# A change to a kernel

A Trainium2 kernel in raw Bass. Each change is traced through the code before it is run; then its result is given, and at the end why.

## The inputs

The reference program's inputs, by name, type and shape:

~~~text
x: float32 [8, 256, 512]
ctx_2048: float32 [8, 256, 512]
L0_attn_Wq: float32 [512, 2048]
L0_attn_Wk: float32 [512, 512]
L0_attn_Wv: float32 [512, 512]
L0_attn_Wo: float32 [2048, 512]
L0_attn_bo: float32 [512]
L0_xattn_ssm_kernel: float32 [32, 512]
L0_xattn_D: float32 [32]
L0_ffn_w_gate_up: float32 [4096, 512]
L0_ffn_w_proj: float32 [512, 2048]
~~~

## The kernel

This version passes the check below. Parts that the changes do not touch are left out, as marked.

~~~python
from contextlib import ExitStack
import concourse.bass as bass
import numpy as np
from concourse import mybir
F32 = mybir.dt.float32
F16 = mybir.dt.float16
BF16 = mybir.dt.bfloat16
I32 = mybir.dt.int32
ALU = mybir.AluOpType
ACT = mybir.ActivationFunctionType
AX_X = mybir.AxisListType.X
ABSMAX = bass.bass_isa.ReduceOp.absmax
P = 128
B, S, D = 8, 256, 512
TT = S // P
DB = D // P
NH, NG, DH = 32, 8, 64
REP = NH // NG
QT, KT = NH // 2, NG // 2
KV = NG * DH
CB = NH * DH // P
CAUSAL = S + P
HM, HD = 32, 8
ND = HD // 2 + 1
WRAP = HD + ND - 1
LB = D // P
HID = 4 * D
HB = HID // P
GROUP = 64
WQT = (2 * HID * D + D * HID) // (P * 512) // B
GUT = 2 * HID // P // B
LN_EPS = 1e-5
RMS_EPS = float(np.finfo(np.float32).eps)
ACT_SCALE = 2.0 ** 8
W_TOP = 2.0 ** 13
V_DOWN = 2.0 ** -17
SQ = 32
CAP = 30.0
SLOPES = [float(np.float32(2.0) ** np.float32(-(h + 1) * 8.0 / NH)) for h in range(NH)]
def decoder_layer(nc, x, ctx_pairs, wq, wk, wv, wo, bo, kern, dcoef, w_gu, w_p, rope_cos, rope_sin, dist, ident, head_rows, out):
    x2_d = nc.dram_tensor("x2_scratch", (B * S, D), F32).ap()
    kpad_d = nc.dram_tensor("kernel_padded", (HM, P + D), F32).ap()
    guq_d = nc.dram_tensor("gate_up_ternary", (2 * HID, D), BF16).ap()
    pq_d = nc.dram_tensor("proj_ternary", (D, HID), BF16).ap()
    x_t = x.rearrange("b (i p) d -> b p i d", p=P)
    x2_t = x2_d.rearrange("(b i p) d -> b p i d", i=TT, p=P)
    out_t = out.rearrange("b (i p) d -> b p i d", p=P)
    gu_t = w_gu.rearrange("(b i p) d -> b p i d", i=GUT, p=P)
    p_t = w_p.rearrange("(r p) (b d) -> b p r d", p=P, b=B)
    guq_t = guq_d.rearrange("(b i p) d -> b p i d", i=GUT, p=P)
    pq_t = pq_d.rearrange("(r p) (b d) -> b p r d", p=P, b=B)
    with ExitStack() as stack:
        def sem(name):
            return stack.enter_context(nc.semaphore(name))
        def sb_in(where):
            return lambda name, shape, dt=F32: where.enter_context(nc.sbuf_tensor(name, shape, dt))
        sb = sb_in(stack)
        bank = stack.enter_context(nc.psum_tensor("bank", [P, 8, 512], F32))
        ident_s = sb("ident_s", [P, P])
        ln_stats = sb("ln_stats", [P, TT, 6])
        ln_mv = sb("ln_mv", [P, TT, 2])
        ln_var = sb("ln_var", [P, TT])
        ln_rstd = sb("ln_rstd", [P, TT])
        ln2_stats = sb("ln2_stats", [P, B * TT, 6])
        ln2_mv = sb("ln2_mv", [P, B * TT, 2])
        ln2_var = sb("ln2_var", [P, B * TT])
        ln2_rstd = sb("ln2_rstd", [P, B * TT])
        exponent = sb("exponent", [P, 1])
        with ExitStack() as p1:
            sb1 = sb_in(p1)
            w_hi = sb1("w_hi", [P, DB, NH * DH + 2 * KV], F16)
            w_lo = sb1("w_lo", [P, DB, NH * DH + 2 * KV], F16)
            hT_hi = sb1("hT_hi", [P, DB, S], F16)
            hT_lo = sb1("hT_lo", [P, DB, S], F16)
            xin = sb1("xin", [P, TT, D])
            wo_hi = sb1("wo_hi", [P, CB, D], F16)
            wo_lo = sb1("wo_lo", [P, CB, D], F16)
            region_a = sb1("region_a", [P, 8192])
            region_b = sb1("region_b", [P, 8192])
            region_c = sb1("region_c", [P, 3 * REP * CAUSAL])
            xres = sb1("xres", [P, TT, D])
            cos_q = sb1("cos_q", [P, S])
            sin_q = sb1("sin_q", [P, S])
            cos_k = sb1("cos_k", [P, S])
            sin_k = sb1("sin_k", [P, S])
            dist_s = sb1("dist_s", [P, CAUSAL])
            bo_s = sb1("bo_s", [P, D])
            head_rows_s = sb1("head_rows_s", [P, 2])
            rsum = sb1("rsum", [P, 2 * S])
            rinv = sb1("rinv", [P, 2 * S // SQ])
            ctx32 = sb1("ctx32", [P, 2, 2, S])
            wffn = sb1("wffn", [P, WQT, 512])
            w_bf = sb1("w_bf", [P, WQT, 512], BF16)
            gsum = sb1("gsum", [P, WQT, 512 // GROUP])
            gscale = sb1("gscale", [P, WQT, 512 // GROUP], BF16)
            gthr = sb1("gthr", [P, WQT, 512 // GROUP])
            ghalf = sb1("ghalf", [P, WQT, 512 // GROUP])
            wmax = sb1("wmax", [P, 4])
            wtop = sb1("wtop", [P, 4])
            wpow = sb1("wpow", [P, 4])
            winv = sb1("winv", [P, 4])
            wscale = sb1("wscale", [P, 4])
            undo_q = sb1("undo_q", [P, 1])
            undo_k = sb1("undo_k", [P, 1])
            undo_o = sb1("undo_o", [P, 1])
            dcol = sb1("dcol", [HM, 1])
        with ExitStack() as p2:
            sb2 = sb_in(p2)
            x2r = sb2("x2r", [P, B * TT, D])
            hbuf = sb2("hbuf", [P, TT, D])
            toep = sb2("toep", [P, 2, D])
            cpair = sb2("cpair", [P, 2, LB * B, WRAP])
            kv = sb2("kv", [P, 2, LB * B, ND * HD])
            outT = sb2("outT", [P, LB, B, HM, HD])
            guT = sb2("guT", [P, DB, 2 * HID], BF16)
            pT = sb2("pT", [P, HB, D], BF16)
            with ExitStack() as p2a:
                sb2a = sb_in(p2a)
                qT = sb2a("qT", [P, LB, B, HM, WRAP])
                prod = sb2a("prod", [P, LB * B, HD, HD])
            with ExitStack() as p3:
                sb3 = sb_in(p3)
                stage = sb3("stage", [P, LB, S])
                h3_hi = sb3("h3_hi", [P, 2, DB, S], F16)
                h3_lo = sb3("h3_lo", [P, 2, DB, S], F16)
                silu = sb3("silu", [P, 2, 2 * S])
                hid = sb3("hid", [P, 2, HB, S])
                square = toep
                sqsum = sb3("sqsum", [P, 2, 2 * S])
                sumT = sb3("sumT", [P, S])
                mean = sb3("mean", [P, S // SQ])
                rms = sb3("rms", [P, S // SQ])
                rmsT = sb3("rmsT", [P, S])
                hn_hi = sb3("hn_hi", [P, HB, S], F16)
                hn_lo = sb3("hn_lo", [P, HB, S], F16)
                ones = sb3("ones", [P, P])
        wq_raw = region_a[:].rearrange("p (k n) -> p k n", k=DB)
        wo_raw = region_b[:].rearrange("p (k n) -> p k n", k=CB)
        wk_raw = region_c[:, 0:DB * KV].rearrange("p (k n) -> p k n", k=DB)
        wv_raw = region_c[:, DB * KV:2 * DB * KV].rearrange("p (k n) -> p k n", k=DB)
        qT1 = region_a[:, 0:QT * S].rearrange("p (j s) -> p j s", j=QT)
        kz = region_a[:, QT * S:QT * S + NG * S].rearrange("p (t v s) -> p t v s", t=KT, v=2)
        v1 = region_b[:, 0:2048].rearrange("p (i g c) -> p i g c", i=TT, g=NG)
        parts = region_b[:, 2048:4096].rearrange("p (n m t s) -> p n m t s", n=2, m=2, t=2)
        ctx_hi = region_b[:, 4096:6144].bitcast(F16).rearrange("p (c s) -> p c s", c=CB)
        ctx_lo = region_b[:, 6144:8192].bitcast(F16).rearrange("p (c s) -> p c s", c=CB)
        sc = region_c[:].rearrange("p (n h c) -> p n h c", n=3, h=REP)
        kpad = w_bf[0:HM].rearrange("p t n -> p (t n)").bitcast(F32)[:, 0:P + D]
        wffn_q = wffn[:].bitcast(BF16)
        W_ORDER = [(wk_raw, NH * DH, KV, w_hi, w_lo), (wv_raw, NH * DH + KV, KV, w_hi, w_lo),
                   (wq_raw, 0, NH * DH, w_hi, w_lo), (wo_raw, 0, D, wo_hi, wo_lo)]
        I_K, I_V, I_Q, I_O = range(4)
        consts_in = sem("consts_in")
        kern_in = sem("kern_in")
        w_in = [sem(f"w_in{n}") for n in range(4)]
        xin_in = sem("xin_in")
        xres_in = sem("xres_in")
        wffn_in = sem("wffn_in")
        wmax_done = sem("wmax_done")
        wtop_done = sem("wtop_done")
        wscale_step = sem("wscale_step")
        w_hi_done = sem("w_hi_done")
        w_lo_done = sem("w_lo_done")
        tables_done = sem("tables_done")
        kpad_step = sem("kpad_step")
        kpad_stored = sem("kpad_stored")
        fills = sem("fills")
        ln_step = sem("ln_step")
        var_done = sem("var_done")
        rstd_done = sem("rstd_done")
        ln_done = sem("ln_done")
        t_filled = sem("t_filled")
        hT_hi_done = sem("hT_hi_done")
        hT_lo_done = sem("hT_lo_done")
        k_filled = sem("k_filled")
        v_filled = sem("v_filled")
        q_filled = sem("q_filled")
        k_parts = sem("k_parts")
        k_summed = sem("k_summed")
        k_ready = sem("k_ready")
        v_ready = sem("v_ready")
# ... lines 182 to 204 left out
        quant_step = sem("quant_step")
        quant_done = sem("quant_done")
        quant_stored = sem("quant_stored")
        x2r_in = sem("x2r_in")
        tern_in = sem("tern_in")
# ... lines 210 to 212 left out
        qT_done = sem("qT_done")
        toep_in = [sem(f"toep_in{p}") for p in range(2)]
        kv_ready = sem("kv_ready")
        y_filled = sem("y_filled")
        y_free = sem("y_free")
# ... lines 218 to 242 left out
        N_CONST = 6
        QUANT_STORES = 16 * (1 + WQT - GUT)
        STEPS = NG + 2
        PREP_AT, TURN_AT = 3, 5
        ROUND_AT, GROUPS_AT = 5, 6
        LATE = 2
        passed = sem("passed")
        def wait_apart(eng, signal, value):
            eng.wait_ge(signal, value)
            eng.sem_inc(passed, 1)
        block = stack.enter_context(nc.Block())
        @block.sync
        def _(sp):
            def load_x(b):
                sp.dma_start(xin[:], x_t[b]).then_inc(xin_in, 16)
            def load_residual(b):
                sp.dma_start(xres[:], x_t[b]).then_inc(xres_in, 16)
            def load_ffn(b):
                sp.dma_start(wffn[:, 0:GUT, :], gu_t[b]).then_inc(wffn_in, 16)
                sp.dma_start(wffn[:, GUT:WQT, :].rearrange("p a (c d) -> p (a c) d", d=S), p_t[b]).then_inc(wffn_in, 16)
            def store_ffn(b):
                sp.wait_ge(quant_done, WQT * (b + 1))
                sp.dma_start(guq_t[b], wffn_q[:, 0:GUT, 0:512]).then_inc(quant_stored, 16)
                for t in range(WQT - GUT):
                    sp.dma_start(pq_t[b, :, 2 * t:2 * t + 2, :],
                                 wffn_q[:, GUT + t, 0:512].rearrange("p (c d) -> p c d", d=S)).then_inc(quant_stored, 16)
            def store_x2(b):
                sp.wait_ge(x2_ready, TT * (b + 1))
                sp.dma_start(x2_t[b], xres[:]).then_inc(x2_stored, 16)
# ... lines 272 to 289 left out
            def load_head(h, p):
                src = bass.AP(kpad_d.tensor, h * (P + D) + 1, [[1, P], [1, D]])
                sp.dma_start(toep[:, p, :], src).then_inc(toep_in[p], 16)
                sp.dma_start(cpair[:, p], ctx_pairs[h]).then_inc(toep_in[p], 16)
            def turn_over(b):
                store_x2(b - 1)
                sp.wait_ge(x2_stored, 16 * b)
                load_residual(b)
                store_ffn(b - 1)
                sp.wait_ge(quant_stored, QUANT_STORES * b)
                load_ffn(b)
            sp.wait_ge(t_filled, TT)
# ... lines 302 to 312 left out
            store_ffn(B - 1)
            sp.wait_ge(quant_stored, QUANT_STORES * B)
            sp.wait_ge(h2_done, 1)
            sp.dma_start_transpose(guT[:], guq_d).then_inc(tern_in, 16)
            sp.wait_ge(tern_in, 16)
            sp.dma_start_transpose(pT[:], pq_d).then_inc(tern_in, 16)
            with sp.Fori(0, HM // 2 - 1) as hp:
                for p in range(2):
                    sp.wait_ge(y_filled, 2 * hp + p + 1)
                    load_head(2 * hp + p + 2, p)
            with sp.Fori(0, B) as b:
                sp.wait_ge(y_done, TT * (b + 1))
                sp.dma_start(out_t[b], x2r[:, bass.ds(TT * b, TT), :]).then_inc(out_stored, 16)
            sp.wait_ge(out_stored, 16 * B)
        @block.tensor
        def _(pe):
            def split_product(dst, pairs, first, last):
                n = len(pairs)
                for k, ((lh, ll), (rh, rl)) in enumerate(pairs):
                    pe.matmul(dst, lh, rh, start=first and k == 0, stop=False)
                    pe.matmul(dst, lh, rl, start=False, stop=False)
                    mm = pe.matmul(dst, ll, rh, start=False, stop=last and k == n - 1)
                return mm
            def turn(b, i):
                pe.wait_ge(ln_done, TT * b + i + 1)
                for k in range(DB):
                    mm = pe.transpose(bank[:, i, k * P:(k + 1) * P], xin[:, i, k * P:(k + 1) * P], ident_s[:])
                mm.then_inc(t_filled, 1)
            def feature_tile(dst, col):
                return split_product(dst, [((w_hi[:, k, col:col + P], w_lo[:, k, col:col + P]), (hT_hi[:, k, :], hT_lo[:, k, :]))
                                           for k in range(DB)], True, True)
            def project_keys(b):
                pe.wait_ge(hT_lo_done, TT * (b + 1))
                for u in range(2):
                    for t in range(2):
                        mm = feature_tile(bank[:, u, t * S:(t + 1) * S], NH * DH + (2 * u + t) * P)
                    mm.then_inc(k_filled, 1)
            def project_queries(b, units):
                for u in units:
                    if u < 2:
                        pe.wait_ge(k_parts, 2 * b + u + 1)
                    else:
                        pe.wait_ge(q_parts, NG * b + u - 1)
                    for t in range(2):
                        mm = feature_tile(bank[:, u % 2, t * S:(t + 1) * S], (2 * u + t) * P)
                    mm.then_inc(q_filled, 1)
            def project_values(b):
                for i in range(TT):
                    pe.wait_ge(q_parts, NG * (b + 1) - 1 + i)
                    mm = split_product(bank[:, i, :],
                                       [((hT_hi[:, k, i * P:(i + 1) * P], hT_lo[:, k, i * P:(i + 1) * P]),
                                         (w_hi[:, k, NH * DH + KV:], w_lo[:, k, NH * DH + KV:])) for k in range(DB)],
                                       True, True)
                    mm.then_inc(v_filled, 1)
# ... lines 367 to 378 left out
            def values(b, g):
                pe.wait_ge(masked, NG * b + g + 1)
                pe.wait_ge(v_ready, TT * (b + 1))
                pe.wait_ge(pv_free, (NG + 1) * b + g + 1)
                n = g % 3
                for o in range(2):
                    dst = bank[:, 6 + o, :].rearrange("p (h s) -> p h s", h=2)
                    pe.matmul(dst, v1[:, 0, g, :], sc[:, n, o:REP:2, 0:S], start=True, stop=False)
                    mm = pe.matmul(dst[:, :, P:S], v1[:, 1, g, :], sc[:, n, o:REP:2, S:CAUSAL], start=False, stop=True)
                    mm.then_inc(pv_filled, 1)
            def output(b, i):
                if i == 0:
                    pe.wait_ge(ctx_lo_done, NG * (b + 1))
                    pe.wait_ge(pv_free, (NG + 1) * b + NG + 1)
                cols = slice(i * P, (i + 1) * P)
                mm = split_product(bank[:, 6 + i, :],
                                   [((ctx_hi[:, c, cols], ctx_lo[:, c, cols]), (wo_hi[:, c, :], wo_lo[:, c, :]))
                                    for c in range(CB)], True, True)
                mm.then_inc(wo_filled, 1)
            def attend(b, first=False, last=False):
                for step in range(STEPS):
                    if step < NG:
                        scores(b, step)
                    if step < TT and not first:
                        output(b - 1, step)
                    if step == NG and not last:
                        project_keys(b + 1)
                    if step == NG + 1 and not last:
                        project_queries(b + 1, range(0, 2))
                    if step >= 2:
                        values(b, step - 2)
                    if step == TURN_AT and not last:
                        for i in range(TT):
                            turn(b + 1, i)
                if not last:
                    project_queries(b + 1, range(2, NG))
                    project_values(b + 1)
# ... lines 416 to 430 left out
            def convolve(h, p):
                pe.wait_ge(kv_ready, h + 1)
                for l in range(LB):
                    dst = bank[:, 4 * p + l, :].rearrange("p (b c) -> p b c", c=HD * HD)[:, :, 0:ND * HD]
                    for m in range(l + 1):
                        d = l - m
                        mm = pe.matmul(dst, toep[:, p, d * P:(d + 1) * P], kv[:, p, m * B:(m + 1) * B, :],
                                       start=(m == 0), stop=(m == l))
                mm.then_inc(y_filled, 1)
# ... lines 440 to 448 left out
            with pe.Fori(1, HM // 2) as hp:
                for p in range(2):
                    pe.wait_ge(y_free, 2 * hp + p - 1)
                    convolve(2 * hp + p, p)
            def turn_out(b):
                pe.wait_ge(staged, b + 1)
                for i in range(TT):
                    for k in range(LB):
                        mm = pe.transpose(bank[:, 6 + i, k * P:(k + 1) * P], stage[:, k, i * P:(i + 1) * P], ident_s[:])
                    mm.then_inc(to_filled, 1)
            def turn_h3(b):
                for i in range(TT):
                    pe.wait_ge(h3_done, TT * b + i + 1)
                    for k in range(DB):
                        mm = pe.transpose(bank[:, 6 + i, k * P:(k + 1) * P], hbuf[:, i, k * P:(k + 1) * P], ident_s[:])
                    mm.then_inc(t3_filled, 1)
            def up(b, p, n, guarded):
                if n == 0:
                    pe.wait_ge(h3_lo_done, TT * (b + 1))
                if guarded:
                    pe.wait_ge(hid_done, HB // 2 * b + n - 1)
                for half in range(2):
                    for t in range(2):
# ... lines 472 to 477 left out
            def sum_squares(b, p, guarded):
                pe.wait_ge(sqsum_done, HB // 2 * (b + 1))
                if guarded:
                    pe.wait_ge(y_done, TT * b)
                for t in range(2):
                    mm = pe.matmul(bank[:, 4, 0:S], ones[:], sqsum[:, p, t * S:(t + 1) * S], start=(t == 0), stop=(t == 1))
                mm.then_inc(sum_filled, 1)
            def down(b):
                for c in range(HB):
                    if c % 4 == 0:
                        pe.wait_ge(hn_lo_done, 4 * b + c // 4 + 1)
                    for i in range(TT):
                        pe.matmul(bank[:, 4 + i, :], hn_hi[:, c, i * P:(i + 1) * P], pT[:, c, :], start=(c == 0), stop=False)
                        mm = pe.matmul(bank[:, 4 + i, :], hn_lo[:, c, i * P:(i + 1) * P], pT[:, c, :], start=False,
                                       stop=(c == HB - 1))
                        if c == HB - 1:
                            mm.then_inc(down_filled, 1)
# ... lines 495 to 519 left out
        def _(act):
            def high(b, i):
                act.wait_ge(t_filled, TT * b + i + 1)
                act.activation(hT_hi[:, :, i * P:(i + 1) * P], bank[:, i, :].rearrange("p (k s) -> p k s", k=DB),
                               ACT.Copy, scale=ACT_SCALE).then_inc(hT_hi_done, 1)
            def project(b):
                for i in range(TT):
                    act.wait_ge(v_filled, TT * b + i + 1)
                    act.activation(v1[:, i, :, 0:DH], bank[:, i, :].rearrange("p (g c) -> p g c", g=NG),
                                   ACT.Copy, scale=V_DOWN).then_inc(v_ready, 1)
            def sign(b, t):
                act.wait_ge(split_done, WQT * b + t + 1)
                act.activation(wffn_q[:, t, :], wffn_q[:, t, :], ACT.Sign).then_inc(sign_done, 1)
            def attend(b, last=False):
                for step in range(STEPS):
                    if step < NG:
                        s = sc[:, step % 3].rearrange("p h c -> p (h c)")
                        act.wait_ge(biased, NG * b + step + 1)
                        act.activation(s, s, ACT.Tanh, scale=1.0 / (DH ** 0.5 * CAP)).then_inc(tanh_done, 1)
                        act.wait_ge(tanh_done, NG * b + step + 1)
                        act.activation(s, s, ACT.Exp, scale=CAP).then_inc(exp_done, 1)
                    if step >= 2:
                        g = step - 2
                        act.wait_ge(pv_free, (NG + 1) * b + g + 2)
                        act.activation(ctx_hi[:, 2 * g:2 * g + 2, :], ctx32[:, g % 2], ACT.Copy).then_inc(ctx_hi_done, 1)
                    if step == TURN_AT and not last:
                        for i in range(TT):
                            high(b + 1, i)
                    if step == ROUND_AT:
                        act.wait_ge(wffn_in, 32 * (b + 1))
                        act.copy(w_bf[:], wffn[:]).then_inc(w_rounded, 1)
                    if step > GROUPS_AT:
                        sign(b, step - GROUPS_AT - 1)
                for t in range(STEPS - GROUPS_AT - 1, WQT):
                    sign(b, t)
                if not last:
                    project(b + 1)
# ... lines 557 to 566 left out
            with act.Fori(0, B) as b:
                for i in range(TT):
# ... lines 569 to 571 left out
                    act.copy(dst[:, :, :, 0:HD], src)
                    act.copy(dst[:, :, :, HD:WRAP], src[:, :, :, 0:WRAP - HD]).then_inc(qT_free, 1)
            def stage_out(b):
                act.copy(stage[:].rearrange("p l (h r) -> p l h r", r=HD),
                         outT[:, :, bass.ds(b, 1), :, :].rearrange("p l a h r -> p l (a h) r")).then_inc(staged, 1)
            def high3(b, p):
                for i in range(TT):
                    act.wait_ge(t3_filled, TT * b + i + 1)
                    act.activation(h3_hi[:, p, :, i * P:(i + 1) * P], bank[:, 6 + i, :].rearrange("p (k s) -> p k s", k=DB),
                                   ACT.Copy, scale=ACT_SCALE).then_inc(h3_hi_done, 1)
            def square_of(b, p, n, first):
                act.wait_ge(hid_done, HB // 2 * b + n + 1)
                if n >= 2 or not first:
                    act.wait_ge(sqsum_done, HB // 2 * b + n - 1)
                act.activation(square[:, n % 2], hid[:, p, 2 * n:2 * n + 2, :].rearrange("p a s -> p (a s)"),
                               ACT.Square).then_inc(square_done, 1)
            def high_hidden(b, p, q):
                act.wait_ge(hn_done, 4 * b + q + 1)
                act.copy(hn_hi[:, 4 * q:4 * q + 4, :], hid[:, p, 4 * q:4 * q + 4, :]).then_inc(hn_hi_done, 1)
            def ffn(b, p, first=False, last=False):
                if not last:
                    act.wait_ge(to_filled, TT * (b + 1))
                    stage_out(b + 1)
                for n in range(HB // 2):
                    act.wait_ge(up_filled, HB // 2 * b + n + 1)
                    act.activation(silu[:, n % 2], bank[:, n % 2, :], ACT.Silu, scale=1.0 / ACT_SCALE).then_inc(silu_done, 1)
                    if n:
# ... lines 599 to 603 left out
                square_of(b, p, HB // 2 - 1, first)
            act.wait_ge(mix_done, HM + 1)
            stage_out(0)
            high3(0, 0)
# ... lines 608 to 617 left out
        def _(dve):
            def statistics(src, i, n):
                dve.bn_stats(ln_stats[:, i, :], src).then_inc(ln_step, 1)
                wait_apart(dve, ln_step, 2 * n + 1)
                dve.bn_aggr(ln_mv[:, i, :], ln_stats[:, i, :]).then_inc(ln_step, 1)
            def standardise(dst, src, i, n, done):
                dve.wait_ge(rstd_done, n + 1)
                dve.tensor_scalar(dst, src, ln_mv[:, i, 0:1], ln_rstd[:, i:i + 1], ALU.subtract, ALU.mult).then_inc(done, 1)
            def prepare(b):
                dve.wait_ge(xin_in, 16 * (b + 1))
                for i in range(TT):
                    statistics(xin[:, i, :], i, TT * b + i)
            def prepared(b):
                for i in range(TT):
                    standardise(xin[:, i, :], xin[:, i, :], i, b, ln_done)
            def low(b, i):
                dve.wait_ge(hT_hi_done, TT * b + i + 1)
                dve.scalar_tensor_tensor(hT_lo[:, :, i * P:(i + 1) * P], bank[:, i, :].rearrange("p (k s) -> p k s", k=DB),
                                         ACT_SCALE, hT_hi[:, :, i * P:(i + 1) * P], ALU.mult, ALU.subtract
                                         ).then_inc(hT_lo_done, 1)
            def rotate(n, u, cos, sin, parts_done):
                src = bank[:, u, :].rearrange("p (t s) -> p t s", t=2)
                def table(t, rows):
                    return t[rows].unsqueeze(1).to_broadcast([rows.stop - rows.start, 2, S])
                dve.tensor_tensor(parts[:, n, 0], src, table(cos, slice(0, P)), ALU.mult)
                lower, upper = slice(0, DH), slice(DH, P)
                dve.tensor_tensor(parts[lower, n, 1], src[upper], table(sin, upper), ALU.mult)
                dve.tensor_tensor(parts[upper, n, 1], src[lower], table(sin, lower), ALU.mult).then_inc(parts_done, 1)
            def rotate_keys(b, first=False):
                if not first:
# ... lines 648 to 654 left out
                for u in range(2):
                    dve.wait_ge(k_summed, 2 * b + u + 1)
                    for v in range(2):
                        last = dve.tensor_scalar(kz[:, 2 * u:2 * u + 2, v, :], parts[:, u, 0], head_rows_s[:, v:v + 1], None, ALU.mult)
                    last.then_inc(k_ready, 1)
            def rotate_queries(b, units):
                for u in units:
                    dve.wait_ge(q_filled, NG * b + u + 1)
                    if u < 2:
                        dve.wait_ge(k_ready, 2 * b + u + 1)
                    else:
                        dve.wait_ge(q_ready, NG * b + u - 1)
                    rotate(u % 2, u % 2, cos_q, sin_q, q_parts)
            def bias(b, g):
                for h in range(REP):
                    dve.wait_ge(sc_filled, REP * (NG * b + g) + h + 1)
                    last = dve.scalar_tensor_tensor(sc[:, g % 3, h, :], dist_s[:], SLOPES[REP * g + h],
                                                    bank[:, 2 + h, 0:CAUSAL], ALU.mult, ALU.add)
                last.then_inc(biased, 1)
            def normalise(b, g):
# ... lines 675 to 677 left out
                dve.wait_ge(rsum_turned, 2 * (NG * b + g) + 2)
                dve.reciprocal(rinv[:], rsum[:].rearrange("p (n c) -> p n c", c=SQ)[:, :, 0]).then_inc(rsum_inverted, 1)
                dve.wait_ge(rsum_inverted, NG * b + g + 1)
                dve.transpose(rsum[:], rinv[:].unsqueeze(2).to_broadcast([P, 2 * S // SQ, SQ])).then_inc(rsum_done, 1)
                dve.wait_ge(rsum_done, NG * b + g + 1)
                if g >= 2:
                    dve.wait_ge(ctx_lo_done, NG * b + g - 1)
                for o in range(2):
                    rows = slice(o * DH, (o + 1) * DH)
                    last = dve.tensor_tensor(ctx32[rows, g % 2], bank[0:DH, 6 + o, :].rearrange("p (h s) -> p h s", h=2),
                                             rsum[rows].rearrange("p (h s) -> p h s", h=2), ALU.mult)
                last.then_inc(pv_free, 1)
            def output(b, i, dst=None):
# ... lines 691 to 693 left out
                scratch = ctx32[:].rearrange("p a h s -> p (a h s)")[:, i * D:(i + 1) * D]
                dve.scalar_tensor_tensor(scratch, bank[:, 6 + i, :], undo_o[:], bo_s[:], ALU.mult, ALU.add).then_inc(wo_undone, 1)
                dve.wait_ge(wo_undone, TT * b + i + 1)
                dve.tensor_tensor(xres[:, i, :] if dst is None else dst, xres[:, i, :], scratch, ALU.add).then_inc(x2_ready, 1)
                if i == TT - 1:
                    dve.sem_inc(pv_free, 1)
            def attend(b, first=False, last=False):
                for step in range(STEPS):
                    if step < NG:
                        bias(b, step)
                    if step < TT and not first:
                        output(b - 1, step)
                    if step == PREP_AT and not last:
                        prepare(b + 1)
                    if step == PREP_AT + 1 and not last:
                        prepared(b + 1)
                    if step == NG and not last:
                        rotate_keys(b + 1)
                    if step == NG + 1 and not last:
                        rotate_queries(b + 1, range(0, 2))
                    if step >= 2:
                        if step == 2 and not first:
                            dve.wait_ge(x2_ready, TT * b)
                        normalise(b, step - 2)
                    if step == GROUPS_AT:
                        dve.wait_ge(w_rounded, b + 1)
                        dve.tensor_reduce(gsum[:], w_bf[:].rearrange("p t (n c) -> p t n c", c=GROUP), AX_X, ALU.add,
                                          apply_absolute_value=True).then_inc(gsum_done, 1)
                    if step == TURN_AT and not last:
                        for i in range(TT):
                            low(b + 1, i)
                if not last:
                    rotate_queries(b + 1, range(2, NG))
            for n, (raw, col, width, hi, lo) in enumerate(W_ORDER):
                dve.wait_ge(w_in[n], 16)
                dve.tensor_reduce(wmax[:, n:n + 1], raw.rearrange("p k n -> p (k n)"), AX_X, ALU.max,
# ... lines 730 to 734 left out
                dve.wait_ge(wtop_done, n + 1)
                one = slice(n, n + 1)
                dve.tensor_scalar(wpow[:, one].bitcast(I32), wtop[:, one].bitcast(I32), 0x7F800000, None,
                                  ALU.bitwise_and).then_inc(wscale_step, 1)
# ... lines 739 to 742 left out
                dve.wait_ge(wscale_step, 4 * n + 3)
                dve.tensor_scalar(wscale[:, one], winv[:, one], W_TOP, None, ALU.mult).then_inc(wscale_step, 1)
                dve.wait_ge(w_hi_done, n + 1)
                dve.scalar_tensor_tensor(lo[:, :, col:col + width], raw, wscale[:, one], hi[:, :, col:col + width],
                                         ALU.mult, ALU.subtract).then_inc(w_lo_done, 1)
            for dst, n, by in ((undo_q, I_Q, 1.0 / (ACT_SCALE * W_TOP)), (undo_k, I_K, 1.0 / (ACT_SCALE * W_TOP))):
                dve.tensor_scalar(dst[:], wpow[:, n:n + 1], by, None, ALU.mult).then_inc(tables_done, 1)
            dve.tensor_scalar(undo_o[:], wpow[:, I_V:I_V + 1], wpow[:, I_O:I_O + 1], 1.0 / (ACT_SCALE * W_TOP * W_TOP * V_DOWN),
                              ALU.mult, ALU.mult).then_inc(tables_done, 1)
            dve.wait_ge(consts_in, 16 * N_CONST)
            dve.wait_ge(tables_done, 3)
            dve.tensor_scalar(cos_k[:], cos_q[:], undo_k[:], None, ALU.mult).then_inc(tables_done, 1)
            dve.tensor_scalar(sin_k[:], sin_q[:], undo_k[:], None, ALU.mult).then_inc(tables_done, 1)
            dve.wait_ge(tables_done, 5)
            dve.tensor_scalar(cos_q[:], cos_q[:], undo_q[:], None, ALU.mult).then_inc(tables_done, 1)
            dve.tensor_scalar(sin_q[:], sin_q[:], undo_q[:], None, ALU.mult).then_inc(tables_done, 1)
            dve.wait_ge(w_lo_done, 4)
            dve.memset(kpad[:, 0:P], 0.0).then_inc(kpad_step, 1)
            dve.wait_ge(kern_in, 32)
            dve.tensor_tensor(kpad[:, P:P + 1], kpad[:, P:P + 1], dcol[:], ALU.add).then_inc(kpad_step, 1)
            for i in range(TT):
                low(0, i)
            dve.wait_ge(tables_done, 7)
            rotate_keys(0, first=True)
            rotate_queries(0, range(NG))
            dve.sem_inc(pv_free, 1)
            attend(0, first=True)
            with dve.Fori(1, B - 1) as b:
                attend(b)
            attend(B - 1, last=True)
            def statistics2(n):
                step = 2 * B * TT + 2 * n
                dve.bn_stats(ln2_stats[:, n, :], x2r[:, n, :]).then_inc(ln_step, 1)
                dve.wait_ge(ln_step, step + 1)
                dve.bn_aggr(ln2_mv[:, n, :], ln2_stats[:, n, :]).then_inc(ln_step, 1)
            dve.wait_ge(x2r_in, 16)
            for n in range((B - 1) * TT):
                statistics2(n)
            for i in range(TT):
                output(B - 1, i, x2r[:, (B - 1) * TT + i, :])
            for i in range(TT):
                dve.wait_ge(x2_ready, TT * (B - 1) + i + 1)
                statistics2((B - 1) * TT + i)
            for n in range(B * TT):
                if n == 0:
                    dve.wait_ge(rstd_done, B + 1)
                if n == (B - 1) * TT:
                    dve.wait_ge(rstd_done, B + 2)
                if n >= 2:
                    dve.wait_ge(qT_free, n - 1)
                dve.tensor_scalar(hbuf[:, n % 2, :], x2r[:, n, :], ln2_mv[:, n, 0:1], ln2_rstd[:, n:n + 1],
                                  ALU.subtract, ALU.mult).then_inc(h2_done, 1)
            dve.wait_ge(qT_free, TT * B)
            dve.wait_ge(quant_stored, QUANT_STORES * B)
            dve.sem_inc(mix_done, 1)
            with dve.Fori(0, HM // 2) as hp:
                for p in range(2):
                    h = 2 * hp + p
                    dve.wait_ge(y_filled, h + 1)
                    y = bank[:, 4 * p:4 * p + 4, :].rearrange("p l (b n r) -> p (l b) n r", b=B, r=HD)
                    q = qT[:, :, :, bass.ds(h, 1), :].rearrange("p l b a r -> p (l b) (a r)")
                    q_ahead = bass.AP(q.tensor, q.offset, [q.ap[0], [HM * WRAP, LB * B], [1, ND], [1, HD]])
                    dve.wait_ge(mix_done, h + 1)
                    dve.tensor_tensor(prod[:, :, :, 0:ND].rearrange("p c r n -> p c n r"), y[:, :, 0:ND, :], q_ahead, ALU.mult)
                    for n in range(1, ND - 1):
                        for lo_r, hi_r, to in ((0, HD - n, n), (HD - n, HD, 0)):
                            last = dve.tensor_tensor(prod[:, :, to:to + hi_r - lo_r, ND - 1 + n], y[:, :, n, lo_r:hi_r],
                                                     q[:, :, lo_r:hi_r], ALU.mult)
                    last.then_inc(y_free, 1)
                    dve.wait_ge(y_free, h + 1)
                    dve.tensor_reduce(outT[:, :, :, bass.ds(h, 1), :].rearrange("p l b a r -> p (l b) (a r)"), prod[:], AX_X,
                                      ALU.add).then_inc(mix_done, 1)
            def residual(b):
                for i in range(TT):
                    tok = x2r[:, bass.ds(TT * b + i, 1), :].rearrange("p a d -> p (a d)")
                    dve.wait_ge(to_filled, TT * b + i + 1)
                    dve.tensor_tensor(tok, bank[:, 6 + i, :], tok, ALU.add).then_inc(x3_done, 1)
                    wait_apart(dve, x3_done, TT * b + i + 1)
                    statistics(tok, i, 2 * B * TT + TT * b + i)
            def residual_standardised(b):
                for i in range(TT):
                    tok = x2r[:, bass.ds(TT * b + i, 1), :].rearrange("p a d -> p (a d)")
                    standardise(hbuf[:, i, :], tok, i, B + 2 + b, h3_done)
            def low3(b, p):
                for i in range(TT):
                    dve.wait_ge(h3_hi_done, TT * b + i + 1)
                    dve.scalar_tensor_tensor(h3_lo[:, p, :, i * P:(i + 1) * P], bank[:, 6 + i, :].rearrange("p (k s) -> p k s", k=DB),
                                             ACT_SCALE, h3_hi[:, p, :, i * P:(i + 1) * P], ALU.mult, ALU.subtract
                                             ).then_inc(h3_lo_done, 1)
            def gated(b, p, n):
                dve.wait_ge(silu_done, HB // 2 * b + n + 1)
                dve.scalar_tensor_tensor(hid[:, p, 2 * n:2 * n + 2, :].rearrange("p a s -> p (a s)"), bank[:, 2 + n % 2, :],
                                         1.0 / ACT_SCALE, silu[:, n % 2], ALU.mult, ALU.mult).then_inc(hid_done, 1)
            def mean_square(b):
                dve.wait_ge(sum_filled, b + 1)
                dve.transpose(sumT[:], bank[:, 4, 0:S]).then_inc(sum_turned, 1)
                wait_apart(dve, sum_turned, b + 1)
                dve.tensor_scalar(mean[:], sumT[:].rearrange("p (n c) -> p n c", c=SQ)[:, :, 0], 1.0 / (HID * ACT_SCALE ** 2),
                                  RMS_EPS / ACT_SCALE ** 2, ALU.mult, ALU.add).then_inc(mean_done, 1)
            def spread_rms(b):
                wait_apart(dve, rms_done, b + 1)
                dve.transpose(rmsT[:], rms[:].unsqueeze(2).to_broadcast([P, S // SQ, SQ])).then_inc(rms_turned, 1)
            def scaled(b, p, q):
                if q == 0:
                    dve.wait_ge(rms_turned, b + 1)
                    dve.wait_ge(square_done, HB // 2 * (b + 1))
                h = hid[:, p, 4 * q:4 * q + 4, :]
                dve.tensor_tensor(h, h, rmsT[:].unsqueeze(1).to_broadcast([P, 4, S]), ALU.mult).then_inc(hn_done, 1)
            def low_hidden(b, p, q):
                dve.wait_ge(hn_hi_done, 4 * b + q + 1)
                rows = slice(4 * q, 4 * q + 4)
                dve.tensor_tensor(hn_lo[:, rows, :], hid[:, p, rows, :], hn_hi[:, rows, :], ALU.subtract).then_inc(hn_lo_done, 1)
            def finish(b):
                for i in range(TT):
                    tok = x2r[:, bass.ds(TT * b + i, 1), :].rearrange("p a d -> p (a d)")
                    dve.wait_ge(down_filled, TT * b + i + 1)
                    dve.scalar_tensor_tensor(tok, bank[:, 4 + i, :], 1.0 / ACT_SCALE, tok, ALU.mult, ALU.add).then_inc(y_done, 1)
            def ffn(b, p, first=False, last=False):
                for n in range(HB // 2):
                    if n == 2 and not first:
                        spread_rms(b - 1)
# ... lines 864 to 876 left out
                if not first:
                    finish(b - 1)
            dve.wait_ge(mix_done, HM + 1)
            dve.memset(ones[:], 1.0).then_inc(ones_done, 1)
            residual(0)
            residual_standardised(0)
            low3(0, 0)
            ffn(0, 0, first=True)
            ffn(1, 1)
            with dve.Fori(1, B // 2 - 1) as i:
                ffn(2 * i, 0)
                ffn(2 * i + 1, 1)
# ... lines 889 to 897 left out
        def _(pool):
            NS = 512 // GROUP
            def deviation(n, steps=None, mv=ln_mv, var=ln_var, rstd=ln_rstd, tiles=slice(0, TT)):
                wait_apart(pool, ln_step, 2 * TT * (n + 1) if steps is None else steps)
                v, r = var[:, tiles], rstd[:, tiles]
                pool.tensor_scalar(v, mv[:, tiles, 1], LN_EPS, None, ALU.add).then_inc(var_done, 1)
                pool.wait_ge(var_done, n + 1)
                pool.tensor_tensor(r, v, exponent[:].to_broadcast([P, tiles.stop - tiles.start]), ALU.pow).then_inc(rstd_done, 1)
            def deviation3(b):
                deviation(B + 2 + b, 2 * TT * (2 * B + b + 1))
            def add_parts(b, units):
                for u in units:
                    pool.wait_ge(q_parts, NG * b + u + 1)
                    pool.tensor_tensor(qT1[:, 2 * u:2 * u + 2, :], parts[:, u % 2, 0], parts[:, u % 2, 1], ALU.add).then_inc(q_ready, 1)
            def mask(b, g):
                wait_apart(pool, exp_done, NG * b + g + 1)
                s = sc[:, g % 3]
                for col in (0, S):
                    last = pool.affine_select(s[:, :, col:col + P], s[:, :, col:col + P], pattern=[[0, REP], [1, P]],
                                              compare_op=ALU.is_ge, fill=0.0, base=0, channel_multiplier=-1)
                last.then_inc(masked, 1)
            def low_ctx(b, g):
                pool.wait_ge(ctx_hi_done, NG * b + g + 1)
                pool.tensor_tensor(ctx_lo[:, 2 * g:2 * g + 2, :], ctx32[:, g % 2], ctx_hi[:, 2 * g:2 * g + 2, :],
                                   ALU.subtract).then_inc(ctx_lo_done, 1)
            def group_scales(b):
                wait_apart(pool, gsum_done, b + 1)
                pool.tensor_scalar(gscale[:], gsum[:], 1.0 / GROUP, 1e-8, ALU.mult, ALU.max).then_inc(gstep, 1)
                wait_apart(pool, gstep, 2 * b + 1)
                pool.tensor_scalar(ghalf[:], gscale[:], 0.5, None, ALU.mult)
                pool.tensor_scalar(gthr[:], gscale[:], 257.0 / 512.0, None, ALU.mult).then_inc(gstep, 1)
                pool.wait_ge(gstep, 2 * b + 2)
            def groups(a):
                return a.rearrange("p (n c) -> p n c", c=GROUP)
            def spread(a, t):
                return a[:, t, :].unsqueeze(2).to_broadcast([P, NS, GROUP])
            def thresholds(b, t):
                w = groups(w_bf[:, t, :])
                pool.tensor_tensor(groups(wffn_q[:, t, 0:512]), w, spread(gthr, t), ALU.add)
                pool.tensor_tensor(groups(wffn_q[:, t, 512:1024]), w, spread(gthr, t), ALU.subtract).then_inc(split_done, 1)
            def ternary(b, t, parts=range(4)):
                base = 3 * (WQT * b + t)
                w, below, above = w_bf[:, t, :], wffn_q[:, t, 0:512], wffn_q[:, t, 512:1024]
                for part in parts:
                    if part == 0:
                        pool.wait_ge(sign_done, WQT * b + t + 1)
                        pool.tensor_tensor(above, above, below, ALU.add).then_inc(quant_step, 1)
                        continue
                    pool.wait_ge(quant_step, base + part)
                    if part == 1:
                        pool.tensor_tensor(groups(above), groups(above), spread(ghalf, t), ALU.mult).then_inc(quant_step, 1)
                    if part == 2:
                        pool.tensor_tensor(below, above, w, ALU.subtract).then_inc(quant_step, 1)
                    if part == 3:
                        pool.tensor_tensor(below, w, below, ALU.add).then_inc(quant_done, 1)
            def late_ternary(b, step):
                for t in range(LATE + 2 * step, LATE + 2 * step + 2):
                    ternary(b, t)
            def attend(b, first=False, last=False):
                for step in range(STEPS):
                    if step < NG:
                        mask(b, step)
                    if step < 2 and not first:
                        late_ternary(b - 1, step)
                    if step == PREP_AT and not last:
                        deviation(b + 1)
                    if step == NG + 1 and not last:
                        add_parts(b + 1, range(0, 2))
                    if step >= 2:
                        low_ctx(b, step - 2)
                    if step == GROUPS_AT:
                        group_scales(b)
                    if step >= GROUPS_AT:
                        thresholds(b, step - GROUPS_AT)
                for n in range(NG - 2):
                    if not last:
                        add_parts(b + 1, range(n + 2, n + 3))
                    if n < 2:
                        thresholds(b, STEPS - GROUPS_AT + n)
                    else:
                        ternary(b, (n - 2) // 2, (range(0, 2), range(2, 4))[n % 2])
            pool.memset(exponent[:], -0.5).then_inc(fills, 1)
            for n in range(4):
                if n == 1:
                    pool.wait_ge(fills, 1)
                    deviation(0)
                pool.wait_ge(wmax_done, n + 1)
                pool.partition_all_reduce(wtop[:, n:n + 1], wmax[:, n:n + 1], P, ABSMAX).then_inc(wtop_done, 1)
            pool.wait_ge(w_lo_done, 4)
            pool.memset(v1[:, :, :, DH:P], 1.0).then_inc(fills, 1)
            add_parts(0, range(NG))
            attend(0, first=True)
            with pool.Fori(1, B - 1) as b:
                attend(b)
            attend(B - 1, last=True)
            for step in range(2):
                late_ternary(B - 1, step)
            for n, tiles in enumerate((slice(0, (B - 1) * TT), slice((B - 1) * TT, B * TT))):
                deviation(B + n, 2 * (B * TT + tiles.stop), ln2_mv, ln2_var, ln2_rstd, tiles)
            with pool.Fori(0, HM // 2) as hp:
                for p in range(2):
                    pool.wait_ge(toep_in[p], 32 * (hp + 1))
                    c = cpair[:, p]
                    ahead = bass.AP(c.tensor, c.offset, [c.ap[0], [WRAP, LB * B], [1, ND], [1, HD]])
                    here = c[:, :, 0:HD].unsqueeze(2).to_broadcast([P, LB * B, ND, HD])
                    pool.tensor_tensor(kv[:, p].rearrange("p c (n r) -> p c n r", r=HD), here, ahead, ALU.mult).then_inc(kv_ready, 1)
            def accumulate(b, p, n):
                wait_apart(pool, square_done, HB // 2 * b + n + 1)
                if n == 0:
                    pool.tensor_copy(sqsum[:, p], square[:, 0]).then_inc(sqsum_done, 1)
                else:
                    pool.wait_ge(sqsum_done, HB // 2 * b + n)
                    pool.tensor_tensor(sqsum[:, p], sqsum[:, p], square[:, n % 2], ALU.add).then_inc(sqsum_done, 1)
            def inverse_rms(b):
                pool.wait_ge(mean_done, b + 1)
                pool.tensor_tensor(rms[:], mean[:], exponent[:].to_broadcast([P, S // SQ]), ALU.pow).then_inc(rms_done, 1)
            def ffn(b, p, first=False, last=False):
                for n in range(HB // 2):
                    accumulate(b, p, n)
                    if n == 0 and not first:
                        inverse_rms(b - 1)
                    if n == 2 and not last:
                        deviation3(b + 1)
            deviation3(0)
            ffn(0, 0, first=True)
            ffn(1, 1)
            with pool.Fori(1, B // 2 - 1) as i:
                ffn(2 * i, 0)
                ffn(2 * i + 1, 1)
            ffn(B - 2, 0)
            ffn(B - 1, 1, last=True)
            inverse_rms(B - 1)
def shape_constants():
    inv_freq = (1.0 / np.float32(10000.0) ** (np.arange(0, DH, 2, dtype=np.float32) / np.float32(DH))).astype(np.float32)
    freqs = inv_freq[:, None] * np.arange(S, dtype=np.float32)[None, :]
    cos = np.tile(np.cos(freqs).astype(np.float32), (4, 1))
    sin = np.tile(np.sin(freqs).astype(np.float32), (4, 1))
    sin[P // 2:] *= -1.0
    t, s = np.arange(P)[:, None], np.arange(S)[None, :]
    dist = np.concatenate([-np.abs(s - t), -np.abs(s[:, P:] - t - P)], axis=1).astype(np.float32)
    second = np.arange(P) // (DH // 2) % 2
    rows = np.stack([1 - second, second], axis=1).astype(np.float32)
    return cos, sin, dist, np.eye(P, dtype=np.float32), rows
def kernel(x, ctx_2048, L0_attn_Wq, L0_attn_Wk, L0_attn_Wv, L0_attn_Wo, L0_attn_bo, L0_xattn_ssm_kernel, L0_xattn_D,
           L0_ffn_w_gate_up, L0_ffn_w_proj):
    import concourse.bacc as bacc
    from concourse.bass_utils import run_bass_kernel_spmd
    def by_tiles(w, heads):
        w = np.asarray(w)
        return w.reshape(D, KT, 2, heads, DH // 2, 2).transpose(0, 1, 3, 5, 2, 4).reshape(D, -1)
    c = np.asarray(ctx_2048).reshape(B, HM, HD, LB, P).transpose(1, 4, 3, 0, 2)[:, ::-1]
    c = np.concatenate([c, c[..., 0:WRAP - HD]], axis=-1).reshape(HM, P, LB * B, WRAP)
    cos, sin, dist, ident, rows = shape_constants()
    arrays = {
# ... lines 1052 to 1057 left out
    aps = [nc.dram_tensor(n, a.shape, mybir.dt.from_np(a.dtype), kind="ExternalInput").ap() for n, a in arrays.items()]
    out = nc.dram_tensor("out", (B, S, D), F32, kind="ExternalOutput").ap()
# ... lines 1060 to 1063 left out
~~~

## The check

Each version is built for the chip and then run in the instruction-level simulator with its race detector on. The run must end, and the outputs must be finite and agree with the reference within bounds. A version can fail by a data race, a semaphore race, a deadlock, NaN or inf, wrong values, a read of memory that it has not written, or a refusal by the build. The simulator fills memory that was never written with NaN and refuses most reads of bytes that still belong to an earlier tile.

## Change 1, to the kernel above

~~~diff
--- before.py
+++ after.py
@@ -89,12 +89,6 @@
             rsum = sb1("rsum", [P, 2 * S])
             rinv = sb1("rinv", [P, 2 * S // SQ])
             ctx32 = sb1("ctx32", [P, 2, 2, S])
-            wffn = sb1("wffn", [P, WQT, 512])
-            w_bf = sb1("w_bf", [P, WQT, 512], BF16)
-            gsum = sb1("gsum", [P, WQT, 512 // GROUP])
-            gscale = sb1("gscale", [P, WQT, 512 // GROUP], BF16)
-            gthr = sb1("gthr", [P, WQT, 512 // GROUP])
-            ghalf = sb1("ghalf", [P, WQT, 512 // GROUP])
             wmax = sb1("wmax", [P, 4])
             wtop = sb1("wtop", [P, 4])
             wpow = sb1("wpow", [P, 4])
@@ -104,6 +98,12 @@
             undo_k = sb1("undo_k", [P, 1])
             undo_o = sb1("undo_o", [P, 1])
             dcol = sb1("dcol", [HM, 1])
+            gsum = sb1("gsum", [P, WQT, 512 // GROUP])
+            gscale = sb1("gscale", [P, WQT, 512 // GROUP], BF16)
+            gthr = sb1("gthr", [P, WQT, 512 // GROUP])
+            ghalf = sb1("ghalf", [P, WQT, 512 // GROUP])
+            wffn = sb1("wffn", [P, WQT, 512])
+            w_bf = sb1("w_bf", [P, WQT, 512], BF16)
         with ExitStack() as p2:
             sb2 = sb_in(p2)
             x2r = sb2("x2r", [P, B * TT, D])
@@ -112,12 +112,19 @@
             cpair = sb2("cpair", [P, 2, LB * B, WRAP])
             kv = sb2("kv", [P, 2, LB * B, ND * HD])
             outT = sb2("outT", [P, LB, B, HM, HD])
-            guT = sb2("guT", [P, DB, 2 * HID], BF16)
-            pT = sb2("pT", [P, HB, D], BF16)
             with ExitStack() as p2a:
                 sb2a = sb_in(p2a)
                 qT = sb2a("qT", [P, LB, B, HM, WRAP])
                 prod = sb2a("prod", [P, LB * B, HD, HD])
+                guT = sb2a("guT", [P, DB, 2 * HID], BF16)
+                pT = sb2a("pT", [P, HB, D], BF16)
+                sqsum = sb2a("sqsum", [P, 2, 2 * S])
+                sumT = sb2a("sumT", [P, S])
+                mean = sb2a("mean", [P, S // SQ])
+                rms = sb2a("rms", [P, S // SQ])
+                rmsT = sb2a("rmsT", [P, S])
+                hn_lo = sb2a("hn_lo", [P, HB, S], F16)
+                ones = sb2a("ones", [P, P])
             with ExitStack() as p3:
                 sb3 = sb_in(p3)
                 stage = sb3("stage", [P, LB, S])
@@ -125,15 +132,8 @@
                 h3_lo = sb3("h3_lo", [P, 2, DB, S], F16)
                 silu = sb3("silu", [P, 2, 2 * S])
                 hid = sb3("hid", [P, 2, HB, S])
+                hn_hi = sb3("hn_hi", [P, HB, S], F16)
                 square = toep
-                sqsum = sb3("sqsum", [P, 2, 2 * S])
-                sumT = sb3("sumT", [P, S])
-                mean = sb3("mean", [P, S // SQ])
-                rms = sb3("rms", [P, S // SQ])
-                rmsT = sb3("rmsT", [P, S])
-                hn_hi = sb3("hn_hi", [P, HB, S], F16)
-                hn_lo = sb3("hn_lo", [P, HB, S], F16)
-                ones = sb3("ones", [P, P])
         wq_raw = region_a[:].rearrange("p (k n) -> p k n", k=DB)
         wo_raw = region_b[:].rearrange("p (k n) -> p k n", k=CB)
         wk_raw = region_c[:, 0:DB * KV].rearrange("p (k n) -> p k n", k=DB)
@@ -793,7 +793,6 @@
                 dve.tensor_scalar(hbuf[:, n % 2, :], x2r[:, n, :], ln2_mv[:, n, 0:1], ln2_rstd[:, n:n + 1],
                                   ALU.subtract, ALU.mult).then_inc(h2_done, 1)
             dve.wait_ge(qT_free, TT * B)
-            dve.wait_ge(quant_stored, QUANT_STORES * B)
             dve.sem_inc(mix_done, 1)
             with dve.Fori(0, HM // 2) as hp:
                 for p in range(2):
@@ -990,17 +989,24 @@
             with pool.Fori(1, B - 1) as b:
                 attend(b)
             attend(B - 1, last=True)
-            for step in range(2):
-                late_ternary(B - 1, step)
-            for n, tiles in enumerate((slice(0, (B - 1) * TT), slice((B - 1) * TT, B * TT))):
-                deviation(B + n, 2 * (B * TT + tiles.stop), ln2_mv, ln2_var, ln2_rstd, tiles)
-            with pool.Fori(0, HM // 2) as hp:
+            late_ternary(B - 1, 0)
+            def products(h, p):
+                c = cpair[:, p]
+                ahead = bass.AP(c.tensor, c.offset, [c.ap[0], [WRAP, LB * B], [1, ND], [1, HD]])
+                here = c[:, :, 0:HD].unsqueeze(2).to_broadcast([P, LB * B, ND, HD])
+                pool.tensor_tensor(kv[:, p].rearrange("p c (n r) -> p c n r", r=HD), here, ahead, ALU.mult).then_inc(kv_ready, 1)
+            early, rest = slice(0, (B - 1) * TT), slice((B - 1) * TT, B * TT)
+            deviation(B, 2 * (B * TT + early.stop), ln2_mv, ln2_var, ln2_rstd, early)
+            pool.wait_ge(toep_in[0], 32)
+            products(0, 0)
+            deviation(B + 1, 2 * (B * TT + rest.stop), ln2_mv, ln2_var, ln2_rstd, rest)
+            pool.wait_ge(toep_in[1], 32)
+            products(1, 1)
+            late_ternary(B - 1, 1)
+            with pool.Fori(1, HM // 2) as hp:
                 for p in range(2):
                     pool.wait_ge(toep_in[p], 32 * (hp + 1))
-                    c = cpair[:, p]
-                    ahead = bass.AP(c.tensor, c.offset, [c.ap[0], [WRAP, LB * B], [1, ND], [1, HD]])
-                    here = c[:, :, 0:HD].unsqueeze(2).to_broadcast([P, LB * B, ND, HD])
-                    pool.tensor_tensor(kv[:, p].rearrange("p c (n r) -> p c n r", r=HD), here, ahead, ALU.mult).then_inc(kv_ready, 1)
+                    products(2 * hp + p, p)
             def accumulate(b, p, n):
                 wait_apart(pool, square_done, HB // 2 * b + n + 1)
                 if n == 0:
~~~

### Trace

1. The hunks in order.
 - p1 allocations: `gsum`, `gscale`, `gthr`, `ghalf`, `wffn`, `w_bf` move from after `ctx32` to the end of p1.
 - p2 and p2a: `guT`, `pT` move behind `qT` and `prod`, followed by `sqsum`, `sumT`, `mean`, `rms`, `rmsT`, `hn_lo`, `ones`.
 - p3: it now ends with `hn_hi`, and the seven others leave it.
 - DVE: `dve.wait_ge(quant_stored, QUANT_STORES * B)` before the mix is removed.
 - Pool: `late_ternary(B - 1, 1)` moves behind both `deviation` calls and the products of heads 0 and 1. The head loop starts at 1.

2. p1 addresses, in bytes per partition after the common tensors (1236 bytes).
 - `w_hi` 0, `w_lo` 24576, `hT_hi` 49152, `hT_lo` 51200, `xin` 53248, `wo_hi` 57344, `wo_lo` 73728.
 - `region_a` 90112, `region_b` 122880, `region_c` 155648, `xres` 174080, tables 178176, `dist_s` 182272, `bo_s` 183808.
 - `rsum` 185888, `ctx32` 188000 to 192096, small scales to 192356, `gsum` to `ghalf` 192384 to 193056, `wffn` 193056 to 205344, `w_bf` 205344 to 211488.
 - The sum of the sizes is unchanged, and the end stays within about 208 KiB.

3. p2 addresses.
 - `x2r` 0, `hbuf` 32768, `toep` 36864, `cpair` 40960, `kv` 44032, `outT` 54272 to 87040, all unmoved.
 - `qT` 87040 to 136192, `prod` to 144384, `guT` to 177152, `pT` to 193536, `sqsum` to 197632, `sumT`, `mean`, `rms`, `rmsT` to 199744, `hn_lo` to 207936, `ones` to 208448.
 - p3: `stage` to 91136, `h3_hi` and `h3_lo` to 99328, `silu` to 103424, `hid` to 136192, `hn_hi` to 144384.
 - p3 therefore ends exactly where `guT` begins, so later phases never touch the weights. The peak fits.

4. Does `stage`, `hid` or `hn_hi` overwrite live `qT` or `prod`? ACT waits `mix_done, HM + 1` = 33 before `stage_out(0)`. The count is one `sem_inc` plus 32 reduces, and each reduce follows `y_free`, so all `qT` and `prod` reads are complete. DVE waits the same value before the FFN. Closed.

5. Do the transposing DMAs overwrite live p1 data?
 - `guT` covers `ctx_lo` (147456 to 155648), `sc`, and `xres` up to 177152. `pT` covers the rest of `xres`, the tables, `dist_s`, `bo_s`, `head_rows_s`, `rsum`, `rinv`, `ctx32`, the small scales with `undo_o`, the group scales and 480 bytes of `wffn`.
 - SP first waits `quant_stored` for all batches, then `h2_done, 1`. The first `h2_done` comes after DVE waited `x2_ready` 15 and 16, thus after the last `xres` plus scratch add. Those adds follow `wo_undone` (`bo_s`, `undo_o` reads) and the PE output product (`ctx_hi`, `ctx_lo` reads). The `wo_filled` wait itself is probably in the partly left out `output`.
 - The PE output waits `ctx_lo_done` and `pv_free`, which lie behind the last `sc` and `rsum` readers and the last attention readers of `ctx32`.
 - `ghalf` is read in part 1 of `ternary`; each part waits for the last, and `store_ffn(B - 1)` waits `quant_done` 48. `wffn` row 0 is read by stores that `quant_stored` covers. Every overlap has an ordering.

6. Is the transpose destination still aligned? The Trainium skill asks for 32-byte alignment on the SBUF side. `guT` moves from 87040 to 144384 and `pT` from 119808 to 177152. Both shifts are 57344 = 1792 * 32, so the residue is unchanged. The second transpose still waits `tern_in, 16`, which keeps one transpose in flight.

7. Is `qT` at 87040 safe? It covers the end of `wo_lo`, `region_a`, `v1` and part of `parts`. ACT writes it from transposes of `hbuf`, which need `h2_done`, hence the end of attention by step 5. `prod` covers the end of `parts` and the start of `ctx_hi`; DVE writes it after `qT_free, TT * B`. Both are clear.

8. What did the removed DVE wait protect? The old `prod` was 185344 to 193536 and the old `wffn` began at 192096, an overlap. The new `prod` ends at 144384 and has none.
 - `ones` (207936 to 208448) still lies in `w_bf`, slots 2 and 3, and DVE writes it after `mix_done` 33. Is that ordered behind Pool's ternary reads? SP issues `load_head` for heads 2 and up only after its own `quant_stored` wait. So head 2's chain `toep_in`, `kv_ready`, `y_filled`, `mix_done` already implies all stores.
 - `sqsum`, `hn_lo`, `sumT`, `mean`, `rms` and `rmsT` over `wffn` are first written later still. The removal holds.

9. Pool's new order: can it deadlock? SP's `store_ffn(B - 1)` waits `quant_done` 48, which needs `late_ternary(B - 1, 1)`, now behind `toep_in[0]` and `toep_in[1]` at 32.
 - After `store_ffn(B - 1)`, SP prints only loads of heads 2 to 31 and the output. Heads 0 and 1 and `x2r` must therefore be issued in the left-out SP lines before it; the diff leaves those alone. What they wait for is not printed.
 - `deviation(B)` waits `ln_step` 2*(16+14) = 60, met by 32 + 28 after `x2r_in`. `deviation(B + 1)` waits 64, met by the last two tiles, which need the PE output and not `quant_done`.
 - DVE no longer waits `quant_stored`, and ACT's `sign` needs only `split_done`, given in `attend`. No printed cycle exists.

10. Values in the ternary steps: `attend` handles t = 0, 1; step 0 handles 2, 3; step 1 handles 4, 5. `base` = 3*(42+4) = 138 for t = 4 equals 3*46 earlier increments. The intervening `deviation` and `products` touch no `quant_step`, `wffn` or `w_bf`.

11. Earlier products: does `kv` overwrite live bytes? `kv[:, 0]` is 44032 to 49152, inside `w_lo`, whose last reader is `project_values(B - 1)`. Pool's `low_ctx` of the last batch lies behind `v_ready` and `v_filled`. `kv[:, 1]`, 49152 to 54272, covers `hT` and part of `xin`, also finished with the projections and turns.
 - `kv_ready` 1 no longer implies the final output's bank reads. `convolve(0, 0)` writes banks 0 to 3, while `output` reads 6 and 7. Banks 4 to 7 belong to head 1, whose product still follows `deviation(B + 1)`. Banks used by the `h2` transposes are in left-out lines; these transposes need `h2_done`, as in step 7.

12. The loop: hp = 1 waits `toep_in[p]` 64, hp = 8 waits 288, hp = 15 waits 512, equal to 16 loads of 32. Load 2 on a parity needs `y_filled`, so each 32-wait sees only its own pair of DMAs, and `kv[:, p]` is rewritten after its convolution. Head counts total 2 + 30 = 32. `products` ignores `h` and uses the static `p`.

13. Weighing: no fault found. The riskiest new access is `guT`/`pT` landing over attention buffers and `wffn`, closed by `sp.wait_ge(quant_stored, QUANT_STORES * B)` with `sp.wait_ge(h2_done, 1)`. The residual risk is an unseen wait in the SP lines before heads 0 and 1 are loaded. The forecast is a pass.

Verdict before the run: it passes the check (chance of passing: 90 in 100).

### Result

The version passed the check.

## Why change 1 passed

A near version failed with a data race:

~~~text
RaceCondition: Single-core race (core 0)
WRITE(prod) without proper synchronization with prior op READ(ghalf) which is Pool instruction #598, but this WRITE is only synchronized with Pool instructions through #595.
Prior Instruction I-7156 :  PL TensorTensor wait:S[quant_step]>=139 out=[dt.bfloat16@wffn_set+4608:[[6144, 128], [1, 512]]] in=[dt.bfloat16@wffn_set+4608:[[6144, 128], [1, 512]], dt.float32@ghalf_set+32:[[48, 128], [1, 8], [0, 64]]] op=AluOpType.mult  update:S[quant_step]++1
[cut]
~~~

From that version to this one:

~~~diff
--- before.py
+++ after.py
@@ -113,10 +113,17 @@
             kv = sb2("kv", [P, 2, LB * B, ND * HD])
             outT = sb2("outT", [P, LB, B, HM, HD])
-            guT = sb2("guT", [P, DB, 2 * HID], BF16)
-            pT = sb2("pT", [P, HB, D], BF16)
             with ExitStack() as p2a:
                 sb2a = sb_in(p2a)
                 qT = sb2a("qT", [P, LB, B, HM, WRAP])
                 prod = sb2a("prod", [P, LB * B, HD, HD])
+                guT = sb2a("guT", [P, DB, 2 * HID], BF16)
+                pT = sb2a("pT", [P, HB, D], BF16)
+                sqsum = sb2a("sqsum", [P, 2, 2 * S])
+                sumT = sb2a("sumT", [P, S])
+                mean = sb2a("mean", [P, S // SQ])
+                rms = sb2a("rms", [P, S // SQ])
+                rmsT = sb2a("rmsT", [P, S])
+                hn_lo = sb2a("hn_lo", [P, HB, S], F16)
+                ones = sb2a("ones", [P, P])
             with ExitStack() as p3:
                 sb3 = sb_in(p3)
@@ -126,13 +133,6 @@
                 silu = sb3("silu", [P, 2, 2 * S])
                 hid = sb3("hid", [P, 2, HB, S])
+                hn_hi = sb3("hn_hi", [P, HB, S], F16)
                 square = toep
-                sqsum = sb3("sqsum", [P, 2, 2 * S])
-                sumT = sb3("sumT", [P, S])
-                mean = sb3("mean", [P, S // SQ])
-                rms = sb3("rms", [P, S // SQ])
-                rmsT = sb3("rmsT", [P, S])
-                hn_hi = sb3("hn_hi", [P, HB, S], F16)
-                hn_lo = sb3("hn_lo", [P, HB, S], F16)
-                ones = sb3("ones", [P, P])
         wq_raw = region_a[:].rearrange("p (k n) -> p k n", k=DB)
         wo_raw = region_b[:].rearrange("p (k n) -> p k n", k=CB)
~~~

The change drops DVE's `dve.wait_ge(quant_stored, QUANT_STORES * B)` and lets Pool run `late_ternary(B - 1, 1)` after the products of heads 0 and 1. DVE can then write `prod` for head 0 while Pool still reads `ghalf`, `w_bf` and `wffn`.

What keeps it right is that `qT` and `prod` come directly after `outT`, ahead of `guT` and `pT`. `prod` then occupies 136192 to 144384 bytes past the common tensors, while `ghalf` is at 192864 to 193056.

In the near version `guT` and `pT` stand before `qT`, so `prod` is 185344 to 193536. That covers `ghalf` and the first 480 bytes of `wffn`. Its message names WRITE(prod) against Pool #598, which reads `ghalf_set+32` after `quant_step` 139. That is part 1 of `ternary` for t = 4, since base is 3 * 46 = 138. DVE was ordered only through Pool #595.

In the starting kernel the removed wait protected the same kind of overlap.

What now lies over that area is ordered elsewhere. The `guT` and `pT` transposes follow SP's `quant_stored` wait. `ones` follows `mix_done` 33, which needs heads loaded after that wait.

The rule comes from the message: tensors sharing bytes need proper synchronization between two engines' accesses to those bytes when one of them is a WRITE.

The trace in hindsight. The forecast was right. Step 8 decided it: it asked what the removed wait protected, found the old `prod` at 185344 to 193536 over `wffn`, and placed the new `prod` clear of it; it did not list `ghalf`. Steps 3 and 5 cover the tensors moved into that area.

One sentence of step 9 is false as written: after `store_ffn(B - 1)` SP also prints the `h2_done` wait and the two transposing DMAs into `guT` and `pT`, not only the loads of heads 2 to 31 and the output. Nothing that Pool's `late_ternary(B - 1, 1)` waits for comes from them, so the conclusion of that step stands. Step 5 also leaves out of its list that `guT` covers the last 3072 bytes of `ctx_hi` (144384 to 147456); the ordering it gives for the `ctx_hi` reads covers them.

Step 9 on the loads of heads 0 and 1, part of step 5 on `wo_filled`, and step 11 on the banks of the `h2` transposes rested on left-out lines. The pass settles, for the simulator, that no deadlock or reported race hides there. A chip run is not run.

To carry over. When a wait is removed and its producer is moved later, compute the byte range of every tensor that the freed engine writes early, and check it against all that the late producer still reads, small scale tensors included.
